# A change to a kernel

A Trainium2 kernel in raw Bass. Each change is traced through the code before it is run; then its result is given, and at the end why.

## The inputs

From the reference program:

~~~python
kernel_name = 'mk_xattn_ffn_d1_seqx_r4_9fed02'
~~~

The reference program's inputs, by name, type and shape:

~~~text
x: float32 [2, 1024, 256]
ctx_1024: float32 [2, 77, 256]
L0_xattn_Wq: float32 [256, 512]
L0_xattn_Wk: float32 [256, 512]
L0_xattn_Wv: float32 [256, 512]
L0_xattn_Wo: float32 [512, 256]
L0_xattn_bo: float32 [256]
L0_ffn_Wg: float32 [16, 256]
L0_ffn_We_gate: float32 [16, 128, 256]
L0_ffn_We_up: float32 [16, 128, 256]
L0_ffn_We_down: float32 [16, 256, 128]
L0_ffn_Ws_gate: float32 [512, 256]
L0_ffn_Ws_up: float32 [512, 256]
L0_ffn_Ws_down: float32 [256, 512]
L0_ffn_Wsg: float32 [1, 256]
~~~

## The kernel

This version passes the check below. Parts that the changes do not touch are left out, as marked.

~~~python
from contextlib import ExitStack
import concourse.bass as bass
from concourse import mybir
ALU = mybir.AluOpType
ACT = mybir.ActivationFunctionType
AX = mybir.AxisListType.X
F32 = mybir.dt.float32
F32R = mybir.dt.float32r
BF16 = mybir.dt.bfloat16
I32 = mybir.dt.int32
U32 = mybir.dt.uint32
P = 128
BANK = 512
XS_RING = 8
YS_RING = 4
LN_EPS = 1e-5
RSQRT_MAGIC = 0x5F3759DF
NEWTON = 3
# ... lines 19 to 25 stand in the diff
    PAIRS = INNER // P
    M = ctx_t.shape[1] // B
    H = 2 * PAIRS
    HM = H * M
    HALF = HM // 2
    HH = H // 2
    KEYS = [min(P, HM - c) for c in range(0, HM, P)]
    KC = len(KEYS)
    SCALE = float(INNER // H) ** -0.5
    TB = N // P
    T = B * TB
    E = w_expert.shape[0]
    EW = w_expert.shape[2]
    NR = w_router.shape[1]
    SJ = w_shared_out.shape[0] // P
    SHID = SJ * P
    G4 = 4
    GT = G4 * P
    SG = 2
    ST = SG * P
# ... lines 46 to 49 left out
    SCORE_W = NR + 1
# ... lines 51 to 53 left out
    LOOP0, LOOP1 = 4, T - 4
    with ExitStack() as ctx:
        def sb(name, shape, dt=F32):
            return ctx.enter_context(nc.sbuf_tensor(name, shape, dt))
        def psum(name, shape):
            return ctx.enter_context(nc.psum_tensor(name, shape, F32))
        def sem(name):
            return ctx.enter_context(nc.semaphore(name))
        x_all = sb("x_all", [P, T, D])
        xn2_all = sb("xn2_all", [P, T, XW])
        x2t_high = sb("x2t_high", [P, KD, T * P], F32R)
        with ExitStack() as early:
            def early_sb(name, shape, dt=F32):
                return early.enter_context(nc.sbuf_tensor(name, shape, dt))
            vt_all = early_sb("vt_all", [P, PAIRS * B * KC * P])
            attn_w = early_sb("attn_w", [P, 4, KD * INNER])
            kt_sb = early_sb("kt_sb", [P, PAIRS, B, 2, M])
            ctx_sb = early_sb("ctx_sb", [P, KD, B * M])
            bo_sb = early_sb("bo_sb", [1, D])
            head0 = early_sb("head0", [1, P])
            early_sb("unused", [P, KD * 2 * SHID - PAIRS * B * 2 * M - (KD * B * M + 7) // 8 * 8 - D - P])
            g_high = early_sb("g_high", [P, B, KD, HM], F32R)
            vo_sb = early_sb("vo_sb", [P, B, KC, D])
            ws_raw = early_sb("ws_raw", [P, KD * 2 * SHID + SJ * D])
            g_low = early_sb("g_low", [P, B, KD, HM], F32R)
            filler = early_sb("filler", [P, D])
        low = sb("low", [P, KD * T * P + SJ * D], F32R)
        hs = sb("hs", [P, 2, 2, SJ, ST], F32R)
        wsi_low = sb("wsi_low", [P, KD, 2 * SHID], F32R)
        expert_bufs = sb("expert_bufs", [P, B * KD * HM + B * KC * D])
        we_sb = sb("we_sb", [P, E, EW])
        wr_sb = sb("wr_sb", [P, KD, NR])
        wr_high = sb("wr_high", [P, KD, NR], F32R)
        wr_low = sb("wr_low", [P, KD, NR], F32R)
        wsi_high = sb("wsi_high", [P, KD, 2 * SHID], F32R)
        wso_high = sb("wso_high", [P, SJ, D], F32R)
        ident = sb("ident", [P, P])
        stats = sb("stats", [P, T, 6])
# ... lines 92 to 97 stand in the diff
        var2 = sb("var2", [P, 2])
# ... lines 99 to 105 stand in the diff
        smax = sb("smax", [P, 2, H])
        ssum = sb("ssum", [P, 2, H])
        srec = sb("srec", [P, 2, H])
        probs = sb("probs", [P, 2, HM])
        pt_sb = sb("pt_sb", [P, KC, P])
        th = sb("th", [P, 2, ST])
        ga = sb("ga", [P, 2, ST])
        hp = sb("hp", [P, 2, ST])
        lg = sb("lg", [P, T, NR])
        lg2 = sb("lg2", [P, T, E])
        eq = sb("eq", [P, T, E])
        oh1 = sb("oh1", [P, T, E])
        oh2 = sb("oh2", [P, T, E])
        top1 = sb("top1", [P, T])
        top2 = sb("top2", [P, T])
        pick = sb("pick", [P, T])
# ... lines 122 to 128 left out
        before = sb("before", [P, E, E])
# ... lines 130 to 146 left out
        turned = psum("turned", [P, 2, BANK])
        result = psum("result", [P, 2, BANK])
        turned_flat = turned[:, :, :].rearrange("p a n -> p (a n)")
        result_x = result[:, 0, 0:D]
        vt_sb = vt_all[:, :].rearrange("p (j b c) -> p j b c", j=PAIRS, b=B)
# ... lines 152 to 156 left out
        gk, xt = (g_high, g_low), (xt_high, xt_low)
        NI = KD * 2 * SHID
        SPLIT = 512
        ws_slices = []
        for c in range(0, NI + SJ * D, SPLIT):
            parts = [w.rearrange("p a b -> p (a b)") for w in
                     ((wsi_high[:, :, :], wsi_low[:, :, :]) if c < NI else (wso_high[:, :, :], wso_low))]
            at = c if c < NI else c - NI
            ws_slices.append((ws_raw[:, c:c + SPLIT], parts[HIGH][:, at:at + SPLIT], parts[LOW][:, at:at + SPLIT]))
        ws_slices.append(tuple(w[:, :, :].rearrange("p k n -> p (k n)") for w in (wr_sb, wr_high, wr_low)))
        SPLITS = [range(n * len(ws_slices) // LOOP0, (n + 1) * len(ws_slices) // LOOP0) for n in range(LOOP0)]
        at = [0]
        def part(n, size):
            view = expert_bufs[:, at[0]:at[0] + n * size].rearrange("p (n c) -> p n c", n=n)
            at[0] += n * size
            return view
        xs, ys = part(XS_RING, XW), part(YS_RING, D)
        xst = part(2, KD * P).rearrange("p n (k c) -> p n k c", k=KD)
# ... lines 175 to 180 stand in the diff
        wqt_sb = attn_w[:, 2, :].rearrange("p (j n) -> p j n", j=PAIRS)
        wo_sb = attn_w[:, 3, :].rearrange("p (j n) -> p j n", j=PAIRS)
# ... lines 183 to 189 stand in the diff
            pos_set experts_set weights_set scattered first_sent rows_set head0_set
            ws_high_set ws_split x2t_low_set shared_in_ps tanh_set ga_set hp_set hs_high_set hs_set down_in_ps shared_added
            xst_in_ps xst_set gu_in_ps eth_set ega_set eh_set eht_in_ps eht_set y_in_ps ys_set
# ... lines 193 to 198 stand in the diff
        results_in = [[sem(f"{c}_in{q}") for c in ("first", "second")] for q in range(T // G4)]
        def g_ps(n):
            return quad[:, min(n, 1), :, :] if n < 2 * KD - 1 else result[:, :, :]
        def vt_ps(j):
            return (turned if j < 2 else result)[:, j % 2, 0:B * M]
        def vo_ps(n):
            return (turned if n % 2 else result)[:, 0, 0:D]
        def rows(ap):
            return ap.rearrange("b (p t) d -> p b t d", p=P)
        def tile_loop(eng, body):
            with eng.Fori(0, (LOOP1 - LOOP0) // 2) as i:
                for c in range(2):
                    body(i * 2 + (LOOP0 + c), c)
        ELOOP = (ET - 3) // XS_RING * XS_RING
        def expert_steps(eng, step):
            for t in range(XS_RING):
                step(t, t, 0, t // YS_RING, True)
            with eng.Fori(1, ELOOP // XS_RING) as i:
                for c in range(XS_RING):
                    step(i * XS_RING + c, c, i, i * (XS_RING // YS_RING) + c // YS_RING, False)
            for t in range(ELOOP, ET):
                step(t, t % XS_RING, t // XS_RING, t // YS_RING, True)
        def apart(eng):
            eng.wait_ge(S["filler_set"], 1)
        block = ctx.enter_context(nc.Block())
        @block.sync
        def _(sp):
# ... lines 226 to 231 stand in the diff
                b, tb = c * G4 // TB, c * G4 % TB
                sp.dma_start(x_all[:, c * G4:(c + 1) * G4, :], rows(x)[:, b, tb:tb + G4, :]).then_inc(x_in[c], 16)
            sp.dma_start(wr_sb[:, :, :], w_router.rearrange("(k p) n -> p k n", p=P)).then_inc(S["wr_in"], 16)
            sp.dma_start(ws_raw[:, 0:NI].rearrange("p (k n) -> p k n", k=KD), w_shared_in.rearrange("(k p) n -> p k n", p=P)).then_inc(S["ws_in"], 16)
            sp.dma_start(ws_raw[:, NI:].rearrange("p (j n) -> p j n", j=SJ), w_shared_out.rearrange("(j p) n -> p j n", p=P)).then_inc(S["ws_in"], 16)
            sp.wait_ge(S["filler_set"], 2)
# ... lines 238 to 246 stand in the diff
            sp.wait_ge(S["scores_in_ps"], T)
            sp.wait_ge(S["rows_filled"], 32)
            SHARE = E // (T - LOOP1)
            we_rows = w_expert.rearrange("e p n -> p e n")
            for t in range(LOOP1, T):
                save(t, t % 2)
                share = slice((t - LOOP1) * SHARE, (t - LOOP1 + 1) * SHARE)
                sp.dma_start(we_sb[:, share, :], we_rows[:, share, :]).then_inc(S["we_in"], 16)
            sp.wait_ge(S["scattered"], 16 * 2 * T)
            for t in range(XS_RING):
                sp.dma_start(xs[:, t, :], xs_dram[t * P:(t + 1) * P, :]).then_inc(xs_in[t], 16)
            def load(t, c, i, r, static):
                if not static or t + XS_RING < ET:
                    sp.wait_ge(ys_sent[c % YS_RING], (r + 1) * 16)
                    sp.dma_start(xs[:, c, :], xs_dram[bass.ds((t + XS_RING) * P, P), :]).then_inc(xs_in[c], 16)
            for t in range(XS_RING):
                load(t, t, 0, t // YS_RING, True)
            with sp.Fori(1, ELOOP // XS_RING - 1) as i:
# ... lines 265 to 268 left out
            for slot in range(YS_RING):
                sp.wait_ge(ys_sent[slot], 16 * len(range(slot, ET, YS_RING)))
            for q in range(T // G4):
                for c, buf in enumerate((first, second)):
                    sp.dma_start(buf[:, q * G4:(q + 1) * G4, :],
# ... lines 274 to 277 left out
            for n, (t, size) in enumerate(stores):
                sp.wait_ge(S["combined"], n + 1)
                b, tb = t // TB, t % TB
                sp.dma_start(out_rows[:, b, tb:tb + size, :], x_all[:, t:t + size, :]).then_inc(S["out_stored"], 16)
            sp.wait_ge(S["out_stored"], 16 * len(stores))
        @block.gpsimd
        def _(pool):
# ... lines 285 to 290 left out
            pool.memset(ident[:, :], 0.0).then_inc(S["ident_cleared"], 1)
# ... lines 292 to 295 left out
            pool.affine_select(out=ident[:, :], in_=ident[:, :], compare_op=ALU.not_equal, fill=1.0, base=0,
# ... lines 297 to 302 left out
            def newton(t, par):
                v, hv, y, w = (z[:, par:par + 1] for z in (var2, half2, rstd2, newton2))
                pool.wait_ge(S["guess2_set"], t + 1)
                for s in range(NEWTON):
                    pool.tensor_tensor(w, y, y, ALU.mult)
                    if s == 0:
                        pool.tensor_scalar(hv, v, -0.5, None, ALU.mult)
                    pool.drain()
                    pool.tensor_scalar(w, w, hv, 1.5, ALU.mult, ALU.add)
                    pool.drain()
                    last = pool.tensor_tensor(y, y, w, ALU.mult)
                    if s < NEWTON - 1:
                        pool.drain()
                last.then_inc(S["rstd2_set"], 1)
            def normalize(t, par):
                pool.wait_ge(S["recip_set"], t + 1)
                p3 = probs[:, par, :].rearrange("p (h m) -> p h m", h=H)
                pool.tensor_tensor(p3, p3, srec[:, par, :].unsqueeze(2).to_broadcast([P, H, M]),
                                   ALU.mult).then_inc(S["probs_set"], 1)
            def split_low(n):
                raw, high, rest = ws_slices[n]
                pool.wait_ge(S["ws_high_set"], n + 1)
                pool.tensor_tensor(rest, raw, high.bitcast(F32), ALU.subtract).then_inc(S["ws_split"], 1)
            normalize(0, 0)
            pool.wait_ge(S["vo_in_ps"], B * KC)
            def step(t, par, static=False):
# ... lines 329 to 332 left out
                if static and t < LOOP0:
                    for n in SPLITS[t]:
                        split_low(n)
            for t in range(LOOP0):
                step(t, t % 2, True)
            tile_loop(pool, step)
            for t in range(LOOP1, T + 1):
# ... lines 340 to 357 left out
            for c in range(2):
# ... lines 359 to 367 left out
                for t in range(T):
                    pool.indirect_dma_start(xs_dram, bass.IndirectOffsetOnAxis(pos[:, c, t:t + 1], 0),
                                            xn2_all[:, t, :], None).then_inc(S["scattered"], 16)
            for t in range(ET):
                pool.wait_ge(S["ys_set"], t + 1)
                pool.indirect_dma_start(results_dram, bass.IndirectOffsetOnAxis(xs[:, t % XS_RING, D:D + 1].bitcast(U32), 0),
# ... lines 374 to 381 left out
        def _(pe):
            mm, transpose = nc.tensor.matmul, nc.tensor.transpose
            def kv_t(w, ps_of, ready):
                for j in range(PAIRS):
                    for k in range(KD):
                        last = mm(ps_of(j), w[:, k, j * P:(j + 1) * P], ctx_sb[:, k, :],
                                  start=(k == 0), stop=(k == KD - 1))
                    last.then_inc(ready, 1)
            def fold_q(n):
# ... lines 391 to 394 left out
                    pe.wait_ge(S["vo_set"], KC)
                for j in range(PAIRS):
                    c = (j % 2) * 2 * M
                    last = mm(g_ps(n)[:, j // 2, c:c + 2 * M], wqt_sb[:, j, k * P:(k + 1) * P],
                              kt_sb[:, j, b, :, :].rearrange("p a m -> p (a m)"), start=True, stop=True)
                last.then_inc(S["g_in_ps"], 1)
            def fold_o(b, slices=range(KC)):
                for c in slices:
                    n = b * KC + c
                    if n >= 2:
                        pe.wait_ge(S["vo_set"], n - 1)
                    pairs = [j for j in range(PAIRS) if j * 2 * M < c * P + KEYS[c] and (j + 1) * 2 * M > c * P]
                    for j in pairs:
                        last = mm(vo_ps(n)[0:KEYS[c], :], vt_sb[:, j, b, c * P:c * P + KEYS[c]], wo_sb[:, j, :],
                                  start=(j == pairs[0]), stop=(j == pairs[-1] and c > 0))
# ... lines 410 to 424 stand in the diff
                    pe.wait_ge(S["shifted"], t - 1)
                for half in range(2):
                    for k in range(KD):
                        for a, b in PASSES:
                            last = mm(quad[:, par, half, 0:HALF], xt[a][:, par, k, :],
                                      gk[b][:, t // TB, k, half * HALF:(half + 1) * HALF],
                                      start=(k == 0 and (a, b) == PASSES[0]), stop=(k == KD - 1 and (a, b) == PASSES[-1]))
                last.then_inc(S["scores_in_ps"], 1)
            def turn_probs(t, par, static=False):
# ... lines 434 to 441 stand in the diff
            def attend(t, par, static=False):
                pe.wait_ge(S["pt_set"], t + 1)
                if not static or t >= 1:
                    pe.wait_ge(S["x2_set"], t)
                for c in range(KC):
                    last = mm(result_x, pt_sb[0:KEYS[c], c, :], vo_sb[0:KEYS[c], t // TB, c, :],
                              start=(c == 0), stop=(c == KC - 1))
                last.then_inc(S["attn_in_ps"], 1)
            def turn_xn2(t, par, static=False):
                pe.wait_ge(S["xn2_set"], t + 1)
                if not static or t >= 1:
                    pe.wait_ge(S["x2t_low_set"], t)
                for k in range(KD):
                    last = transpose(result[:, 1, k * P:(k + 1) * P], xn2[:, par, k * P:(k + 1) * P], ident[:, :])
                last.then_inc(S["xn2t_in_ps"], 1)
            pe.wait_ge(S["kv_w_in"], 32)
# ... lines 458 to 464 stand in the diff
            pe.wait_ge(S["vt_set"], 2 * PAIRS)
            pe.wait_ge(S["wo_in"], 16)
            pe.wait_ge(S["bo_in"], 16)
# ... lines 468 to 480 stand in the diff
            pe.wait_ge(S["g_set"], B * KD)
            fold_o(1)
            pe.wait_ge(S["vo_set"], B * KC)
            def step(t, par, static=False, meanwhile=None):
                turn_probs(t, par, static)
                if meanwhile:
# ... lines 487 to 494 stand in the diff
            def logits(g):
                pe.wait_ge(S["x2t_low_set"], G4 * (g + 1))
                if g >= 2:
                    pe.wait_ge(S["lt_set"], g - 1)
                for k in range(KD):
                    for a, b in PASSES:
                        last = mm(quad[0:NR, 1, g % 2, :], wr[a][:, k, :], x2t[b][:, k, g * GT:(g + 1) * GT],
                                  start=(k == 0 and (a, b) == PASSES[0]), stop=(k == KD - 1 and (a, b) == PASSES[-1]))
                last.then_inc(S["lt_in_ps"], 1)
            def turn_logits(g):
                pe.wait_ge(S["lt_set"], g + 1)
                for t in range(G4 * g, G4 * (g + 1)):
                    last = transpose(turned[:, 0, t * SCORE_W:t * SCORE_W + NR], lt_sb[:, t * P:(t + 1) * P], ident[0:NR, 0:NR])
                last.then_inc(S["logits_in_ps"], 1)
            def shared_in(g, slices=range(SJ)):
                for j in slices:
# ... lines 511 to 513 left out
                    for half in range(2):
                        c = half * SHID + j * P
                        for k in range(KD):
                            for a, b in PASSES:
                                last = mm(quad[:, n % 4 // 2, n % 2, half * ST:(half + 1) * ST], wsi[a][:, k, c:c + P],
                                          x2t[b][:, k, g * ST:(g + 1) * ST],
                                          start=(k == 0 and (a, b) == PASSES[0]), stop=(k == KD - 1 and (a, b) == PASSES[-1]))
                    last.then_inc(S["shared_in_ps"], 1)
            def shared_out(g):
                pe.wait_ge(S["hs_set"], (g + 1) * SJ)
                for t in range(SG):
# ... lines 525 to 527 left out
                    for j in range(SJ):
                        for a, b in PASSES:
                            last = mm(result[:, t % 2, 0:D], hs[:, g % 2, a, j, t * P:(t + 1) * P], wso[b][:, j, :],
                                      start=(j == 0 and (a, b) == PASSES[0]), stop=(j == SJ - 1 and (a, b) == PASSES[-1]))
                    last.then_inc(S["down_in_ps"], 1)
            for t in range(LOOP0):
                step(t, t % 2, True)
            tile_loop(pe, step)
            for t in range(LOOP1, T - 1):
                step(t, t % 2, True)
            pe.wait_ge(S["ws_split"], len(ws_slices))
            pe.wait_ge(S["shifted"], T)
# ... lines 540 to 555 left out
            ranks = turned[:, 1, 0:T * E]
            mm(ranks, earlier[:, :], picked[:, :, :].rearrange("p t e -> p (t e)"), start=True, stop=False)
            for t in range(T - 1):
                later = T - 1 - t
                last = mm(turned[:, 1, (t + 1) * E:T * E].rearrange("p (t e) -> p t e", e=E), ones[:, :],
                          picked[:, t, :].unsqueeze(1).to_broadcast([P, later, E]), start=False, stop=(t == T - 2))
            last.then_inc(S["ranks_in_ps"], 1)
# ... lines 563 to 568 left out
            def weights_at(t):
                return pe.value_load(expert_off[0:1, bass.ds(t, 1)], min_val=0, max_val=(E - 1) * EW)
            def turn_xs(t, slot, par, load_no):
                pe.wait_ge(xs_in[slot], load_no * 16)
                for k in range(KD):
                    last = transpose(turned[:, par, k * P:(k + 1) * P], xs[:, slot, k * P:(k + 1) * P], ident[:, :])
                last.then_inc(S["xst_in_ps"], 1)
            def expert_in(t, par, off):
                pe.wait_ge(S["xst_set"], t + 1)
                for k in range(KD):
                    last = mm(quad[:, 0, par, 0:2 * P], xst[:, par, k, :], we_flat[:, bass.ds(off + k * 2 * P, 2 * P)],
                              start=(k == 0), stop=(k == KD - 1))
                last.then_inc(S["gu_in_ps"], 1)
            def turn_h(t, par):
                pe.wait_ge(S["eh_set"], t + 1)
                transpose(quad[:, 1, par, 0:P], eh[:, par, :], ident[:, :]).then_inc(S["eht_in_ps"], 1)
            def expert_out(t, par, off, static=False):
# ... lines 586 to 588 left out
                mm(result[:, par, 0:D], eht[:, par, :], we_flat[:, bass.ds(off + KD * 2 * P, D)],
                   start=True, stop=True).then_inc(S["y_in_ps"], 1)
            pe.wait_ge(S["experts_set"], 1)
            pe.wait_ge(S["we_in"], 16 * (T - LOOP1))
# ... lines 593 to 608 left out
                if not static or t + 2 < ET:
                    expert_in(t + 2, c % 2, offs[c + 2])
                if not static or t + 3 < ET:
                    offs[c + 3] = weights_at(t + 3)
                expert_out(t, c % 2, offs[c], static)
                if c == XS_RING - 1:
                    for n in range(3):
                        nc.regs_mov(carried[n], offs[XS_RING + n])
            expert_steps(pe, expert_step)
            pe.wait_ge(S["ys_set"], ET)
            for g in range(NG_FIRST, NG):
                shared_in(g)
            for g in range(NG_FIRST, NG):
                shared_out(g)
        @block.scalar
        def _(act):
# ... lines 625 to 630 stand in the diff
                for a in range(2):
                    q = slice(a * P // 2, (a + 1) * P // 2)
                    at = (2 * j + a) * M
                    copy(vt_sb[q, j, :, at:at + M],
                         vt_ps(j)[q, :].rearrange("p (b m) -> p b m", b=B)).then_inc(S["vt_set"], 1)
            def g_out(n):
                act.wait_ge(S["g_in_ps"], n + 1)
# ... lines 638 to 654 stand in the diff
            vo_out(1)
            xt_out(0, 0, True)
# ... lines 657 to 662 stand in the diff
            xt_out(2, 0, True)
            g_out(3)
            for c in range(KC):
                vo_out(KC + c)
            def pt_out(t):
                act.wait_ge(S["pt_in_ps"], t + 1)
                copy(pt_sb[:, 0:KC - 1, :].rearrange("p c k -> p (c k)"), turned[:, 0, :])
                copy(pt_sb[0:KEYS[-1], KC - 1, :], turned[0:KEYS[-1], 1, 0:P]).then_inc(S["pt_set"], 1)
            def xn2t_out(t):
                act.wait_ge(S["xn2t_in_ps"], t + 1)
                copy(x2t_high[:, :, bass.ds(t * P, P)],
                     result[:, 1, 0:KD * P].rearrange("p (k c) -> p k c", k=KD)).then_inc(S["xn2t_set"], 1)
            def step(t, par, static=False):
                pt_out(t)
                if not static or t + 1 < T:
                    exps(t + 1, 1 - par)
                if not static or t + 3 < T:
                    xt_out(t + 3, 1 - par, static)
                if not static or t >= 2:
                    xn2t_out(t - 2)
                if static and t < LOOP0:
                    for n in SPLITS[t]:
                        split_high(n)
            def split_high(n):
                raw, high, _ = ws_slices[n]
                if n == 0:
                    act.wait_ge(S["ws_in"], 32)
                    act.wait_ge(S["wr_in"], 16)
                copy(high, raw).then_inc(S["ws_high_set"], 1)
# ... lines 692 to 697 stand in the diff
            for t in range(LOOP1, T):
                step(t, t % 2, True)
            def shared_tanh(n):
                act.wait_ge(S["shared_in_ps"], n + 1)
                if n >= 2:
                    act.wait_ge(S["ga_set"], n - 1)
                nc.scalar.activation(th[:, n % 2, :], quad[:, n % 4 // 2, n % 2, 0:ST], ACT.Tanh,
                                     scale=0.5).then_inc(S["tanh_set"], 1)
            def hs_high(n):
                g, j = n // SJ, n % SJ
                act.wait_ge(S["hp_set"], n + 1)
                if g >= 2:
                    act.wait_ge(S["down_in_ps"], (g - 1) * SG)
                copy(hs[:, g % 2, HIGH, j, :], hp[:, n % 2, :]).then_inc(S["hs_high_set"], 1)
            logits_out(0)
            logits_out(1)
# ... lines 714 to 726 left out
            nc.scalar.activation(tgate[:, :], lg[:, :, E], ACT.Tanh, scale=0.5).then_inc(S["tgate_set"], 1)
            nc.scalar.activation(egap[:, :], gap[:, :], ACT.Exp).then_inc(S["egap_set"], 1)
# ... lines 729 to 732 left out
            def xst_out(t, par, static=False):
# ... lines 734 to 736 left out
                copy(xst[:, par, :, :].rearrange("p k c -> p (k c)"), turned[:, par, 0:D]).then_inc(S["xst_set"], 1)
            def expert_tanh(t, par, static=False):
# ... lines 739 to 741 left out
                nc.scalar.activation(eth[:, par, :], quad[:, 0, par, 0:P], ACT.Tanh,
                                     scale=0.5).then_inc(S["eth_set"], 1)
            def y_out(t, c, r, static):
# ... lines 745 to 747 left out
                nc.scalar.activation(ys[:, c % YS_RING, :], result[:, c % 2, 0:D], ACT.Copy,
                                     scale=xs[:, c, D + 1:D + 2]).then_inc(S["ys_set"], 1)
# ... lines 750 to 767 left out
        def _(dve):
# ... lines 769 to 779 left out
            for j in range(PAIRS):
                dve.wait_ge(S["kt_in_ps"], j + 1)
                for a in range(2):
                    q = slice(a * P // 2, (a + 1) * P // 2)
                    v.tensor_copy(kt_sb[q, j, :, a, :],
                                  quad[q, j // 2, j % 2, 0:B * M].rearrange("p (b m) -> p b m", b=B)).then_inc(S["kt_set"], 1)
            def norm1_stats(t0, t1):
                for t in range(t0, t1):
                    if t % G4 == 0:
                        dve.wait_ge(x_in[t // G4], 16)
                    ins = v.bn_stats(stats[:, t, :], x_all[:, t, :])
                return ins
            def norm1(t0, t1, stats_end):
                linked(stats_end)
                for t in range(t0, t1):
                    ins = v.bn_aggr(moments1[:, t, :], stats[:, t, :])
                linked(ins)
                va, y, w = (z[:, t0:t1] for z in (var1, rstd1, newton1))
                linked(v.tensor_scalar(va, moments1[:, t0:t1, 1], LN_EPS, None, ALU.add))
                linked(v.tensor_scalar(w.bitcast(I32), va.bitcast(I32), 1, None, ALU.logical_shift_right))
                linked(v.tensor_scalar(y.bitcast(I32), w.bitcast(I32), -1.0, float(RSQRT_MAGIC), ALU.mult, ALU.add))
                for _ in range(NEWTON):
# ... lines 802 to 813 stand in the diff
                v.tensor_tensor(half(g_low), g_ps(n)[:, :, 0:HALF], half(g_high).bitcast(F32),
                                ALU.subtract).then_inc(S["g_set"], 1)
# ... lines 816 to 822 stand in the diff
                v.tensor_reduce(smax[:, par, :].rearrange("p (a h) -> p a h", a=2),
                                quad[:, par, :, 0:HALF].rearrange("p a (h m) -> p a h m", h=HH), AX,
                                ALU.max).then_inc(S["max_found"], 1)
            def shift(t, par, static=False):
                dve.wait_ge(S["max_found"], t + 1)
                if not static or t >= 2:
                    dve.wait_ge(S["pt_in_ps"], t - 1)
                v.tensor_tensor(probs[:, par, :].rearrange("p (a h m) -> p a h m", a=2, h=HH),
                                quad[:, par, :, 0:HALF].rearrange("p a (h m) -> p a h m", h=HH),
                                smax[:, par, :].rearrange("p (a h) -> p a h", a=2).unsqueeze(3).to_broadcast([P, 2, HH, M]),
                                ALU.subtract).then_inc(S["shifted"], 1)
            def sums(t, par):
                dve.wait_ge(S["exps_set"], t + 1)
                v.tensor_reduce(ssum[:, par, :], probs[:, par, :].rearrange("p (h m) -> p h m", h=H), AX,
                                ALU.add).then_inc(S["summed"], 1)
            def invert(t, par):
# ... lines 839 to 850 stand in the diff
            maxima(0, 0)
            shift(0, 0, True)
            g_rest(2)
            sums(0, 0)
            norm1_stats(2 * G4, 2 * G4 + 2)
            invert(0, 0)
            norm1_stats(2 * G4 + 2, T - 2)
            xt_rest(2, 0)
            g_rest(3)
            norm1(G4, T, norm1_stats(T - 2, T))
            def residual(t):
                dve.wait_ge(S["attn_in_ps"], t + 1)
                v.tensor_tensor(x_all[:, t, :], result_x, x_all[:, t, :], ALU.add).then_inc(S["x2_set"], 1)
            def norm2_stats(t):
                apart(dve)
                dve.wait_ge(S["x2_set"], t + 1)
                v.bn_stats(stats2[:, :], x_all[:, t, :]).then_inc(S["stats2_set"], 1)
# ... lines 868 to 879 left out
            def norm2_guess(t, par):
                dve.wait_ge(S["halved2_set"], t + 1)
                v.tensor_scalar(rstd2[:, par:par + 1].bitcast(I32), newton2[:, par:par + 1].bitcast(I32), -1.0,
                                float(RSQRT_MAGIC), ALU.mult, ALU.add).then_inc(S["guess2_set"], 1)
            def apply2(t, par, static=False):
                dve.wait_ge(S["rstd2_set"], t + 1)
                if not static or t >= 2:
                    dve.wait_ge(S["xn2t_in_ps"], t - 1)
                    dve.wait_ge(xn2_saved[par], 8 * (t - par))
                v.tensor_scalar(xn2[:, par, :], x_all[:, t, :], moments2[:, par, 0:1], rstd2[:, par:par + 1],
                                ALU.subtract, ALU.mult).then_inc(S["xn2_set"], 1)
            def x2t_rest(t):
                dve.wait_ge(S["xn2t_set"], t + 1)
                tile = bass.ds(t * P, P)
                v.tensor_tensor(x2t_low[:, :, tile], result[:, 1, 0:KD * P].rearrange("p (k c) -> p k c", k=KD),
                                x2t_high[:, :, tile].bitcast(F32), ALU.subtract).then_inc(S["x2t_low_set"], 1)
            def step(t, par, static=False):
                other = 1 - par
                softmax = not static or t + 1 < T
                second = not static or 1 <= t <= T
# ... lines 900 to 907 stand in the diff
                    residual(t - 1)
                if not static or 3 <= t <= T:
                    x2t_rest(t - 3)
                if second:
                    norm2_stats(t - 1)
                if softmax:
                    sums(t + 1, other)
                if second:
                    norm2_moments(t - 1, other)
                if softmax:
                    invert(t + 1, other)
                if second:
                    norm2_var(t - 1, other)
                if ahead:
                    xt_rest(t + 3, other)
                if second:
                    norm2_halve(t - 1, other)
                if not static or t >= 2:
                    apply2(t - 2, par, static)
                if second:
                    norm2_guess(t - 1, other)
            for t in range(LOOP0):
                step(t, t % 2, True)
            tile_loop(dve, step)
# ... lines 932 to 936 left out
            def gate_h(n):
                dve.wait_ge(S["tanh_set"], n + 1)
                v.scalar_tensor_tensor(ga[:, n % 2, :], th[:, n % 2, :], 1.0, quad[:, n % 4 // 2, n % 2, 0:ST], ALU.add,
                                       ALU.mult).then_inc(S["ga_set"], 1)
            def up_h(n):
# ... lines 942 to 945 left out
                v.tensor_tensor(hp[:, n % 2, :], ga[:, n % 2, :], quad[:, n % 4 // 2, n % 2, ST:2 * ST],
                                ALU.mult).then_inc(S["hp_set"], 1)
            def hs_rest(n):
# ... lines 949 to 952 left out
                v.tensor_tensor(hs[:, g % 2, LOW, j, :], hp[:, n % 2, :], hs[:, g % 2, HIGH, j, :].bitcast(F32),
                                ALU.subtract).then_inc(S["hs_set"], 1)
            for t in range(LOOP1, T + 1):
# ... lines 956 to 965 left out
            linked(v.tensor_copy(lg[:, :, :], turned[:, 0, 0:T * SCORE_W].rearrange("p (t n) -> p t n", n=SCORE_W)[:, :, 0:NR]))
            dve.wait_ge(S["consts_set"], 5)
            def choose(l, top, oh, n):
                linked(v.tensor_reduce(top, l, AX, ALU.max))
                linked(v.tensor_tensor(eq[:, :, :], l, te(top), ALU.is_equal))
                linked(v.tensor_tensor(eq[:, :, :], eq[:, :, :], first_rank, ALU.mult))
# ... lines 972 to 978 left out
            marked(v.scalar_tensor_tensor(lg2[:, :, :], oh1[:, :, :], MASKED, lg[:, :, 0:E], ALU.mult, ALU.add))
# ... lines 980 to 982 left out
            v.tensor_tensor(gap[:, :], top2[:, :], top1[:, :], ALU.subtract).then_inc(S["gaps_set"], 1)
# ... lines 984 to 989 left out
            linked(v.tensor_scalar(gap[:, :], egap[:, :], 2.0, 2.0, ALU.mult, ALU.add))
            linked(v.reciprocal(w12[:, 0, :], gap[:, :]))
            v.tensor_tensor(w12[:, 1, :], w12[:, 0, :], egap[:, :], ALU.mult).then_inc(S["weights_set"], 1)
# ... lines 993 to 1001 left out
            marked(v.tensor_tensor(lg2[:, 0:E, :], before[:, :, :], ntiles[:, :].unsqueeze(1).to_broadcast([P, E, E]), ALU.mult))
# ... lines 1003 to 1007 left out
            marked(v.tensor_scalar(base_row[:, :], base[:, :], float(P), None, ALU.mult))
            up_h(5)
            wait_marked()
            linked(v.tensor_tensor(lg2[:, :, :], turned[:, 1, 0:T * E].rearrange("p (t e) -> p t e", e=E),
                                   base_row[:, :].unsqueeze(1).to_broadcast([P, T, E]), ALU.add))
            for c, oh in enumerate((oh1, oh2)):
                linked(v.tensor_tensor(eq[:, :, :], oh[:, :, :], lg2[:, :, :], ALU.mult))
# ... lines 1015 to 1020 left out
            linked(v.tensor_scalar(sgate[:, :], tgate[:, :], 0.25, 0.25, ALU.mult, ALU.add))
            def add_shared(t):
                dve.wait_ge(S["down_in_ps"], t + 1)
                v.scalar_tensor_tensor(x_all[:, t, :], result[:, t % 2, 0:D], sgate[:, t:t + 1],
                                       x_all[:, t, :], ALU.mult, ALU.add).then_inc(S["shared_added"], 1)
            def experts_of_tiles():
# ... lines 1027 to 1030 left out
                linked(v.tensor_scalar(ewf[:, :], ewf[:, :], float(E - 1), float(EW), ALU.min, ALU.mult))
# ... lines 1032 to 1043 left out
            def expert_h(t, par, static=False):
                dve.wait_ge(S["eth_set"], t + 1)
                v.scalar_tensor_tensor(ega[:, par, :], eth[:, par, :], 1.0, quad[:, 0, par, 0:P], ALU.add,
                                       ALU.mult).then_inc(S["ega_set"], 1)
# ... lines 1048 to 1050 left out
                v.tensor_tensor(eh[:, par, :], ega[:, par, :], quad[:, 0, par, P:2 * P], ALU.mult).then_inc(S["eh_set"], 1)
# ... lines 1052 to 1063 left out
            def combine(t, size, results):
                v.tensor_tensor(x_all[:, t:t + size, :], x_all[:, t:t + size, :], results[:, t:t + size, :],
# ... lines 1066 to 1080 left out
            v.tensor_tensor(x_all[:, T - G4:T, :], x_all[:, T - G4:T, :], first[:, T - G4:T, :], ALU.add).then_inc(S["first_added"], 1)
            dve.wait_ge(results_in[ADDED][1], 16)
            dve.wait_ge(S["first_added"], 1)
            combine(T - G4, G4 // 2, second)
            combine(T - G4 // 2, G4 // 2, second)
def kernel(**inputs):
    import numpy as np
    import concourse.bacc as bacc
    from concourse.bass_utils import run_bass_kernel_spmd
    a = {k: np.asarray(v) for k, v in inputs.items()}
    x, c = a["x"], a["ctx_1024"]
    B, N, D = x.shape
    M = c.shape[1]
    gate, up, down = a["L0_ffn_We_gate"], a["L0_ffn_We_up"], a["L0_ffn_We_down"]
    E, HID, _ = gate.shape
    KD = D // P
    gu = np.concatenate([gate, up], axis=1).transpose(0, 2, 1).reshape(E, KD, P, 2 * HID)
# ... lines 1098 to 1103 stand in the diff
        "wq_t": a["L0_xattn_Wq"].T,
        "wo": a["L0_xattn_Wo"],
        "bo": a["L0_xattn_bo"],
        "w_router": np.concatenate([a["L0_ffn_Wg"], a["L0_ffn_Wsg"]], axis=0).T,
        "w_expert": w_expert,
        "w_shared_in": np.concatenate([a["L0_ffn_Ws_gate"], a["L0_ffn_Ws_up"]], axis=0).T,
        "w_shared_out": a["L0_ffn_Ws_down"].T,
    }
    nc = bacc.Bacc("TRN2", target_bir_lowering=False, num_devices=1)
    named, args = {}, []
    for name, v in arrays.items():
        v = np.ascontiguousarray(v)
        named[f"in_{name}"] = v
        args.append(nc.dram_tensor(f"in_{name}", v.shape, mybir.dt.from_np(v.dtype), kind="ExternalInput").ap())
    args.append(nc.dram_tensor("out_x", (B, N, D), F32, kind="ExternalOutput").ap())
    build(nc, *args)
    r = run_bass_kernel_spmd(nc, [named], core_ids=[0])
    return r.results[0]["out_x"]
~~~

## The check

Each version is built for the chip and then run in the instruction-level simulator with its race detector on. The run must end, and the outputs must be finite and agree with the reference within bounds. A version can fail by a data race, a semaphore race, a deadlock, NaN or inf, wrong values, a read of memory that it has not written, or a refusal by the build. The simulator fills memory that was never written with NaN and refuses most reads of bytes that still belong to an earlier tile.

## Change 1, to the kernel above

~~~diff
--- before.py
+++ after.py
@@ -19,7 +19,7 @@
 MASKED = -3.0e38
 HIGH, LOW = 0, 1
 PASSES = ((HIGH, HIGH), (HIGH, LOW), (LOW, HIGH))
-def build(nc, x, ctx_t, wk, wv, wq_t, wo, bo, w_router, w_expert, w_shared_in, w_shared_out, out):
+def build(nc, x, x_t, ctx_t, wk, wv, wq_t, wo, bo, w_router, w_expert, w_shared_in, w_shared_out, out):
     B, N, D = x.shape
     KD = D // P
     INNER = wk.shape[1]
@@ -92,6 +92,8 @@
         moments1 = sb("moments1", [P, T, 2])
         var1 = sb("var1", [P, T])
         rstd1 = sb("rstd1", [P, T])
+        exp_scale = sb("exp_scale", [P, T])
+        wq_mean = sb("wq_mean", [P, PAIRS])
         newton1 = sb("newton1", [P, T])
         stats2 = sb("stats2", [P, 6])
         moments2 = sb("moments2", [P, 2, 2])
@@ -99,7 +101,7 @@
         half2 = sb("half2", [P, 2])
         rstd2 = sb("rstd2", [P, 2])
         newton2 = sb("newton2", [P, 2])
-        xn1 = sb("xn1", [P, 2, D])
+        xt_raw = sb("xt_raw", [P, 2, KD * P])
         xt_high = sb("xt_high", [P, 2, KD, P], F32R)
         xt_low = sb("xt_low", [P, 2, KD, P], F32R)
         xn2 = sb("xn2", [P, 2, D])
@@ -175,6 +177,7 @@
         eth, ega, eh, eht = part(2, P), part(2, P), part(2, P), part(2, P)
         first = xn2_all[:, :, 0:D]
         spare = th[:, 0, 0:ET * (XW - D)].rearrange("p (t c) -> p t c", t=ET)
+        wq_spare = th[:, 0, :]
         lt_sb = expert_bufs[0:NR, 0:T * P]
         wk_sb = attn_w[:, 0, :].rearrange("p (k n) -> p k n", k=KD)
         wv_sb = attn_w[:, 1, :].rearrange("p (k n) -> p k n", k=KD)
@@ -183,7 +186,7 @@
         names = """kv_w_in wv_in wq_in wo_in bo_in wr_in ws_in we_in rows_filled filler_set blocks_cleared
             ident_cleared ident_set kt_in_ps kt_set vt_in_ps vt_set g_in_ps g_high_set g_set vo_in_ps vo_set
             dve_link pool_link consts_set
-            xn1_set xt_in_ps xt_high_set xt_set scores_in_ps max_found shifted exps_set summed recip_set probs_set
+            rstd1_set wq_mean_set wq_set xt_high_set xt_set scores_in_ps max_found shifted exps_set summed recip_set probs_set
             pt_in_ps pt_set attn_in_ps x2_set stats2_set moments2_set var2_set halved2_set guess2_set
             rstd2_set xn2_set xn2t_in_ps xn2t_set
             lt_in_ps lt_set logits_in_ps picked_set picked_t_set ranks_in_ps counts_in_ps gaps_set egap_set tgate_set
@@ -193,6 +196,7 @@
             choices_added first_added combined out_stored""".split()
         S = {n: sem(n) for n in names}
         x_in = [sem(f"x_in{c}") for c in range(T // G4)]
+        xt_in = [sem(f"xt_in{c}") for c in range(2)]
         xn2_saved = [sem(f"xn2_saved{c}") for c in range(2)]
         xs_in = [sem(f"xs_in{c}") for c in range(XS_RING)]
         ys_sent = [sem(f"ys_sent{c}") for c in range(YS_RING)]
@@ -226,6 +230,8 @@
             sp.dma_start(ctx_sb[:, :, :], ctx_t.rearrange("(k p) m -> p k m", p=P)).then_inc(S["kv_w_in"], 16)
             sp.dma_start(wk_sb[:, :, :], wk.rearrange("(k p) n -> p k n", p=P)).then_inc(S["kv_w_in"], 16)
             sp.dma_start(wqt_sb[:, :, :], wq_t.rearrange("(j p) n -> p j n", p=P)).then_inc(S["wq_in"], 16)
+            for t in range(2):
+                sp.dma_start(xt_raw[:, t, :], x_t[:, t, :]).then_inc(xt_in[t], 16)
             sp.dma_start(wv_sb[:, :, :], wv.rearrange("(k p) n -> p k n", p=P)).then_inc(S["wv_in"], 16)
             sp.dma_start(wo_sb[:, :, :], wo.rearrange("(j p) n -> p j n", p=P)).then_inc(S["wo_in"], 16)
             for c in range(1, T // G4):
@@ -238,9 +244,19 @@
             xs_rows = xs_dram.rearrange("(r p) d -> p r d", p=P)
             sp.dma_start(xs_rows[:, :, 0:D], filler[:, :].unsqueeze(1).to_broadcast([P, ET, D])).then_inc(S["rows_filled"], 16)
             sp.dma_start(xs_rows[:, :, D:XW], spare[:, :, :]).then_inc(S["rows_filled"], 16)
+            def load_xt(t, par):
+                sp.wait_ge(S["xt_set"], t - 1)
+                sp.dma_start(xt_raw[:, par, :], x_t[:, bass.ds(t, 1), :].rearrange("p t c -> p (t c)")).then_inc(xt_in[par], 16)
             def save(t, par):
+                if isinstance(t, int):
+                    if t + 4 < T:
+                        load_xt(t + 4, par)
+                else:
+                    load_xt(t + 4, par)
                 sp.wait_ge(S["xn2_set"], t + 1)
                 sp.dma_start(xn2_all[:, t, 0:D], xn2[:, par, :]).then_inc(xn2_saved[par], 16)
+            for t in range(2, 4):
+                load_xt(t, t % 2)
             for t in range(LOOP0):
                 save(t, t % 2)
             tile_loop(sp, save)
@@ -410,15 +426,6 @@
                     if c == 0:
                         last = mm(vo_ps(n)[0:KEYS[c], :], head0[:, :], bo_sb[:, :], start=False, stop=True)
                     last.then_inc(S["vo_in_ps"], 1)
-            def turn_x(t, par, static=False):
-                pe.wait_ge(S["xn1_set"], t + 1)
-                if not static or t >= 3:
-                    pe.wait_ge(S["pt_set"], t - 2)
-                if static and 1 <= t < 3:
-                    pe.wait_ge(S["xt_set"], t)
-                for k in range(KD):
-                    last = transpose(turned[:, 1, (k + 1) * P:(k + 2) * P], xn1[:, par, k * P:(k + 1) * P], ident[:, :])
-                last.then_inc(S["xt_in_ps"], 1)
             def scores(t, par, static=False):
                 pe.wait_ge(S["xt_set"], t + 1)
                 if not static or t >= 2:
@@ -434,8 +441,6 @@
                 pe.wait_ge(S["probs_set"], t + 1)
                 if not static or t >= 1:
                     pe.wait_ge(S["pt_set"], t)
-                if not static or t + 2 < T:
-                    pe.wait_ge(S["xt_set"], t + 3)
                 for c in range(KC):
                     last = transpose(turned_flat[0:KEYS[c], c * P:(c + 1) * P], probs[:, par, c * P:c * P + KEYS[c]], ident[:, :])
                 last.then_inc(S["pt_in_ps"], 1)
@@ -458,7 +463,7 @@
             kv_t(wk_sb, lambda j: quad[:, j // 2, j % 2, 0:B * M], S["kt_in_ps"])
             pe.wait_ge(S["wv_in"], 16)
             kv_t(wv_sb, vt_ps, S["vt_in_ps"])
-            pe.wait_ge(S["wq_in"], 16)
+            pe.wait_ge(S["wq_set"], PAIRS)
             pe.wait_ge(S["kt_set"], 2 * PAIRS)
             fold_q(0)
             fold_q(1)
@@ -468,13 +473,10 @@
             pe.wait_ge(S["head0_set"], 1)
             fold_o(0, range(2))
             pe.wait_ge(S["ident_set"], 1)
-            turn_x(0, 0, True)
-            turn_x(1, 1, True)
             pe.wait_ge(S["g_set"], KD)
             scores(0, 0, True)
             fold_q(2)
             fold_o(0, range(2, KC))
-            turn_x(2, 0, True)
             fold_q(3)
             pe.wait_ge(S["g_set"], KD + 1)
             scores(1, 1, True)
@@ -487,8 +489,6 @@
                     meanwhile()
                 if not static or t + 2 < T:
                     scores(t + 2, par, static)
-                if not static or t + 3 < T:
-                    turn_x(t + 3, 1 - par, static)
                 attend(t, par, static)
                 if not static or t >= 2:
                     turn_xn2(t - 2, par, static)
@@ -625,6 +625,14 @@
             copy = nc.scalar.copy
             act.dma_start(x_all[:, 0:G4, :], rows(x)[:, 0, 0:G4, :]).then_inc(x_in[0], 16)
             act.dma_start(bo_sb[:, :], bo.unsqueeze(0)).then_inc(S["bo_in"], 16)
+            act.wait_ge(S["wq_in"], 16)
+            for j in range(PAIRS):
+                nc.scalar.activation(wq_spare, wqt_sb[:, j, :], ACT.Copy, scale=-1.0 / D,
+                                     accum_out=wq_mean[:, j:j + 1]).then_inc(S["wq_mean_set"], 1)
+            act.wait_ge(S["wq_mean_set"], PAIRS)
+            for j in range(PAIRS):
+                nc.scalar.activation(wqt_sb[:, j, :], wqt_sb[:, j, :], ACT.Identity,
+                                     bias=wq_mean[:, j:j + 1]).then_inc(S["wq_set"], 1)
             act.wait_ge(S["blocks_cleared"], 2)
             for j in range(PAIRS):
                 act.wait_ge(S["vt_in_ps"], j + 1)
@@ -638,17 +646,18 @@
                 copy(g_high[:, n // KD, n % KD, :].rearrange("p (a c) -> p a c", a=2),
                      g_ps(n)[:, :, 0:HALF]).then_inc(S["g_high_set"], 1)
             def xt_out(t, par, static=False):
-                act.wait_ge(S["xt_in_ps"], t + 1)
+                act.wait_ge(xt_in[par], 8 * (t - par) + 16)
                 if not static or t >= 2:
                     act.wait_ge(S["scores_in_ps"], t - 1)
-                copy(xt_high[:, par, :, :].rearrange("p k c -> p (k c)"), turned[:, 1, P:P + D]).then_inc(S["xt_high_set"], 1)
+                copy(xt_high[:, par, :, :].rearrange("p k c -> p (k c)"), xt_raw[:, par, :]).then_inc(S["xt_high_set"], 1)
             def vo_out(n):
                 act.wait_ge(S["vo_in_ps"], n + 1)
                 b, c = n // KC, n % KC
                 copy(vo_sb[0:KEYS[c], b, c, :], vo_ps(n)[0:KEYS[c], :]).then_inc(S["vo_set"], 1)
             def exps(t, par, static=False):
                 act.wait_ge(S["shifted"], t + 1)
-                nc.scalar.activation(probs[:, par, :], probs[:, par, :], ACT.Exp, scale=SCALE).then_inc(S["exps_set"], 1)
+                nc.scalar.activation(probs[:, par, :], probs[:, par, :], ACT.Exp,
+                                     scale=exp_scale[:, bass.ds(t, 1)]).then_inc(S["exps_set"], 1)
             g_out(0)
             g_out(1)
             vo_out(0)
@@ -657,6 +666,7 @@
             xt_out(1, 1, True)
             g_out(2)
             vo_out(2)
+            act.wait_ge(S["rstd1_set"], 1)
             exps(0, 0)
             for c in range(3, KC):
                 vo_out(c)
@@ -692,6 +702,7 @@
             def logits_out(g):
                 act.wait_ge(S["lt_in_ps"], g + 1)
                 copy(lt_sb[:, g * GT:(g + 1) * GT], quad[0:NR, 1, g % 2, :]).then_inc(S["lt_set"], 1)
+            act.wait_ge(S["rstd1_set"], 2)
             for t in range(LOOP0):
                 step(t, t % 2, True)
             tile_loop(act, step)
@@ -802,12 +813,7 @@
                     linked(v.tensor_tensor(w, y, y, ALU.mult))
                     linked(v.scalar_tensor_tensor(w, w, -0.5, va, ALU.mult, ALU.mult))
                     linked(v.scalar_tensor_tensor(y, w, 1.5, y, ALU.add, ALU.mult))
-            def apply1(t, par, static=False):
-                if not static or t >= 2:
-                    dve.wait_ge(S["xt_in_ps"], t - 1)
-                tt = bass.ds(t, 1)
-                v.tensor_scalar(xn1[:, par, :], x_all[:, t, :], moments1[:, t, 0:1], rstd1[:, tt],
-                                ALU.subtract, ALU.mult).then_inc(S["xn1_set"], 1)
+                v.tensor_scalar(exp_scale[:, t0:t1], y, SCALE, None, ALU.mult).then_inc(S["rstd1_set"], 1)
             def g_rest(n):
                 dve.wait_ge(S["g_high_set"], n + 1)
                 half = lambda w: w[:, n // KD, n % KD, :].rearrange("p (a c) -> p a c", a=2)
@@ -816,7 +822,7 @@
             def xt_rest(t, par):
                 dve.wait_ge(S["xt_high_set"], t + 1)
                 flat = lambda w: w[:, par, :, :].rearrange("p k c -> p (k c)")
-                v.tensor_tensor(flat(xt_low), turned[:, 1, P:P + D], flat(xt_high).bitcast(F32),
+                v.tensor_tensor(flat(xt_low), xt_raw[:, par, :], flat(xt_high).bitcast(F32),
                                 ALU.subtract).then_inc(S["xt_set"], 1)
             def maxima(t, par):
                 dve.wait_ge(S["scores_in_ps"], t + 1)
@@ -839,12 +845,9 @@
                 dve.wait_ge(S["summed"], t + 1)
                 v.reciprocal(srec[:, par, :], ssum[:, par, :]).then_inc(S["recip_set"], 1)
             norm1(0, G4, norm1_stats(0, G4))
-            apply1(0, 0, True)
+            xt_rest(0, 0)
             g_rest(0)
-            apply1(1, 1, True)
             g_rest(1)
-            xt_rest(0, 0)
-            apply1(2, 0, True)
             norm1_stats(G4, G4 + 2)
             xt_rest(1, 1)
             norm1_stats(G4 + 2, G4 + 4)
@@ -900,8 +903,6 @@
                 ahead = not static or t + 3 < T
                 if softmax:
                     maxima(t + 1, other)
-                if ahead:
-                    apply1(t + 3, other, static)
                 if softmax:
                     shift(t + 1, other, static)
                 if second:
@@ -1098,6 +1099,7 @@
     w_expert = np.concatenate([gu[:, k] for k in range(KD)] + [down.transpose(0, 2, 1)], axis=2)
     arrays = {
         "x": x,
+        "x_t": x.reshape(B, P, N // P, KD, P).transpose(4, 0, 2, 3, 1).reshape(P, B * N // P, D),
         "ctx_t": c.transpose(2, 0, 1).reshape(D, B * M),
         "wk": a["L0_xattn_Wk"],
         "wv": a["L0_xattn_Wv"],
~~~

### Trace

1. Hunks in order.
- `build` gains `x_t`.
- New SBUF `exp_scale [P,T]` and `wq_mean [P,PAIRS]`.
- `xn1` is replaced by `xt_raw`, of equal size.
- `wq_spare = th[:, 0, :]`.
- Semaphores `rstd1_set`, `wq_mean_set`, `wq_set` replace `xn1_set` and `xt_in_ps`. `xt_in[2]` is added.
- SP loads tiles 0 and 1 of `x_t`, then 2 and 3 after the filler DMAs, then `t + 4` inside `save`.
- PE loses `turn_x` and its waits, and `fold_q` now follows `wq_set`.
- ACT centres `wqt_sb`, `xt_out` reads `xt_raw`, and `exps` takes a pointer scale.
- DVE loses `apply1`, writes `exp_scale`, and `xt_rest` reads `xt_raw`.
- The host builds the transposed `x_t`.

2. Shapes. `fold_q(0..3)` and the wait `g_set >= B * KD` fit B=2, KD=2. `n < 2 * KD - 1` then sends n=3 to `result`. So D=256. `wqt_sb[:, j, :]` has KD*P = 256 columns and `th[:, 0, :]` has ST = 256, so the shapes match. The added SBUF is T + PAIRS words per partition, which is small.

3. Is the algebra right? Each row of `wqt_sb` runs over D. Copy with scale -1/D and the accumulator output gives minus the row mean. Identity with that bias centres the row, and x·(w − mean w) equals (x − mean x)·w. The factor rstd is positive and per token, so it can move past the maximum into `scale=exp_scale`, whose value is rstd times SCALE. The wait `wq_mean_set >= PAIRS` stands between accumulator write and bias read, which closes the same-engine read-after-write.

4. Host layout. `rows` maps token p*TB + t to partition p. `x.reshape(B, P, N // P, KD, P)` has axes (b, p, t, k, c), and `transpose(4, 0, 2, 3, 1)` gives (c, b, t, k, p). Reshaping to (P, T, D) puts feature c of chunk k on partition c and tokens along the row, as `xt[a][:, par, k, :]` needs.

5. `exp_scale` before use. `norm1(0, G4, ...)` fills columns 0..3 and raises `rstd1_set` to 1, and ACT waits for 1 before `exps(0, 0)`. The second `norm1` raises it to 2, and ACT waits for 2 before its steps, so `exps(1)` onward is covered. The last Newton write is `linked`, so `y` is settled before it is scaled.

6. Ring reuse of `xt_raw`. `load_xt(t)` waits `xt_set >= t - 1`, meaning `xt_rest(t-2)` has finished. That step followed `xt_high_set`, so the ACT read is over too. `xt_out` waits `8 * (t - par) + 16`: t=0 gives 16, t=2 gives 32, t=5 with par=1 gives 48. The previous load of a slot was already consumed, so only one DMA per semaphore is in flight. The full multiple of 16 is what the Trainium skill's DMA page requires. The overwrites are ordered.

7. `xt_high` and `xt_low` reuse. ACT waits `scores_in_ps >= t - 1`, so `scores(t-2)` has ended before the copy, and DVE follows through `xt_high_set`. The removed PE wait on `xt_set` in `turn_probs` protected `turned` bank 1, which no longer holds x. `pt_out` and `turn_probs` still exchange `pt_in_ps` and `pt_set`.

8. `wq_spare` against `spare`. Both lie in `th[:, 0, ...]`. ACT writes all 256 columns after `wq_in`. SP reads the leading ones in the `rows_filled` DMA after `filler_set >= 2`. Does something order them? The lines that write `spare` and increment `filler_set` are left out. They predate `wq_set`, though a transitive path through an older semaphore could exist. No printed line shows one, so this remains a possible race.

9. Does SP load early enough? SP executes its waits in order. After tiles 0 and 1 it issues `load_xt(2)` once `xt_set >= 1` and `load_xt(3)` once `xt_set >= 2`. DVE runs `xt_rest(0,0)` and `xt_rest(1,1)` in its prologue, so both go. Then come the static calls of `save`:
- `save(0, 0)`: `load_xt(4, 0)` waits `xt_set >= 3`, then SP waits `xn2_set >= 1`.
- `save(1, 1)`: `load_xt(5, 1)` waits `xt_set >= 4`, then SP waits `xn2_set >= 2`.

Load 5 therefore stands behind `xn2_set >= 1`.

10. The consumers. DVE `step(t)` runs `xt_rest(t + 3, other)`, then `norm2_halve`, then `apply2(t - 2, ...)`.
- Step 0: `xt_rest(3)` needs load 3, which is issued. No `apply2`.
- Step 1: `xt_rest(4)` needs load 4, issued at the head of `save(0)`; `xt_set >= 3` was met by `xt_rest(2)`. No `apply2`, since t < 2.
- Step 2: `xt_rest(5, 1)` comes first and waits `xt_high_set >= 6`. `apply2(0)`, the first increment of `xn2_set`, comes after it.

11. Who raises `xt_high_set` to 6? ACT step 2 calls `xt_out(5, 1)`, which waits `xt_in[1] >= 48`. Loads 1 and 3 have given 32, and the third 16 comes only from load 5. The chain is: SP before load 5 waits for `xn2_set` 1; that needs DVE `apply2(0)`; that is behind DVE `xt_rest(5)`; that needs ACT `xt_out(5)`; that needs load 5. The cycle closes.

12. Does another place increment `xn2_set` or issue load 5? The printed text has one `xn2_set` increment, in `apply2`, and one source of load 5, `save(1)`. T exceeds 5, because `LOOP0, LOOP1 = 4, T - 4` encloses a pipelined loop, so `ahead` holds at t=2. Earlier code did not have this tie: DVE's own `apply1` fed PE and SP only saved results. The loads run one tile too late for a lookahead of three against an `xn2_set` that lags by two.

13. Weighing. Layout, scaling and ring protection hold. The `th` overlap could be reported earlier, but it rests on unseen lines. The cycle at tile 5 holds on every schedule, since the SP, ACT and DVE streams are all in order. The forecast is a hang in step 2 of the main phase.

Verdict before the run: it deadlocks (chance of passing: 3 in 100).

### Result

The version failed with a data race.

~~~text
RaceCondition: Single-core race (core 0)
WRITE(th) without proper synchronization with prior op READ(th) that updates rows_filled to 32, but this WRITE only waited on rows_filled >= 0. The prior op is SDMA packets on HWDGE queue of SP (qSPDynamicHW) engines 0,1,2,3,4,5,6,7,8,9,10,11,12,13,14,15 (#14 on engine 0).
Prior Instruction I-67 :  SP DMACopy out=[dt.float32@tokens_by_expert_set+256:[[260, 128], [33280, 47], [1, 4]]] in=[dt.float32@th_set:[[512, 128], [4, 47], [1, 4]]] queue=qSPDynamicHW mode=Copy oob_is_err=True cce_op=AluOpType.bypass single_packet=False ant_dge_precooked=True  update:S[rows_filled]+=16
Current Instruction I-3056 : ACT Activation wait:S[wq_in]>=16 out=[dt.float32@th_set:[[512, 128], [1, 256]], dt.float32@wq_mean_set:[[4, 128], [1, 1]]] in=[dt.float32@attn_w_set+2048:[[4096, 128], [1, 256]], 0, -0.00390625, 0] func=ActivationFunctionType.Copy  update:S[wq_mean_set]++1
~~~

## Trying a fix

Step 8 found it: I-3056, waiting only on `wq_in`, writes 256 columns of `th`; I-67 reads 47*4 of them and raises `rows_filled` to 32. The scratch needs the other half, with its four rewrites ordered. Steps 9 to 11's cycle remains, so loads must lead saves by one more tile.

~~~diff
--- before.py
+++ after.py
@@ -178,5 +178,5 @@
         first = xn2_all[:, :, 0:D]
         spare = th[:, 0, 0:ET * (XW - D)].rearrange("p (t c) -> p t c", t=ET)
-        wq_spare = th[:, 0, :]
+        wq_spare = th[:, 1, :]
         lt_sb = expert_bufs[0:NR, 0:T * P]
         wk_sb = attn_w[:, 0, :].rearrange("p (k n) -> p k n", k=KD)
@@ -249,16 +249,16 @@
                 sp.dma_start(xt_raw[:, par, :], x_t[:, bass.ds(t, 1), :].rearrange("p t c -> p (t c)")).then_inc(xt_in[par], 16)
             def save(t, par):
-                if isinstance(t, int):
-                    if t + 4 < T:
-                        load_xt(t + 4, par)
-                else:
-                    load_xt(t + 4, par)
                 sp.wait_ge(S["xn2_set"], t + 1)
                 sp.dma_start(xn2_all[:, t, 0:D], xn2[:, par, :]).then_inc(xn2_saved[par], 16)
+            def load_save(t, par):
+                load_xt(t + 4, par)
+                save(t - 1, 1 - par)
             for t in range(2, 4):
                 load_xt(t, t % 2)
-            for t in range(LOOP0):
-                save(t, t % 2)
-            tile_loop(sp, save)
+            load_xt(4, 0)
+            for t in range(1, LOOP0):
+                load_save(t, t % 2)
+            tile_loop(sp, load_save)
+            save(LOOP1 - 1, (LOOP1 - 1) % 2)
             sp.wait_ge(S["scores_in_ps"], T)
             sp.wait_ge(S["rows_filled"], 32)
@@ -628,4 +628,6 @@
             act.wait_ge(S["wq_in"], 16)
             for j in range(PAIRS):
+                if j:
+                    act.wait_ge(S["wq_mean_set"], j)
                 nc.scalar.activation(wq_spare, wqt_sb[:, j, :], ACT.Copy, scale=-1.0 / D,
                                      accum_out=wq_mean[:, j:j + 1]).then_inc(S["wq_mean_set"], 1)
~~~

`th[:, 1, :]` is disjoint from `spare`. Load `t + 4` now precedes the wait for `xn2_set >= t`, which `apply2(t - 1)` meets only after `xt_rest(t + 4)`, so the cycle opens. The loop's last load is tile T - 1, and `save(LOOP1 - 1)` restores the one displaced save. Left-out users of `th` and numerical bounds remain as risks; a pass is more likely than not. Chance of passing: 77 in 100.

The patched version passed the check.

The run bears out that the race on `th` is gone and that the loads and saves run to the end; it was not run on a chip. It cures both faults. "its four rewrites" miscounts: with `PAIRS` at 4 there are four writes and three rewrites. The waits between them were not tested alone, so their need is not proven. Given up: `save(t - 1)` now stands behind `load_xt(t + 4)`, one load later.

## Why change 1 failed

The rule, from the message, is that a write must be ordered after the completion of a prior read of the same bytes. The `wq_in` DMA stands in SP's stream before the `spare` DMA, so a wait on it says nothing about that later read. In the kernel before change 1, ACT did not write `th` this early.

For the second fault: an engine that takes its waits in order must issue a load before it waits for anything that the load's own consumer precedes. Before the change no load that a save's wait depended on stood among the saves; the `we_sb` loads between the last four saves feed only the later expert stage.

A chip would be exposed too. The Trainium skill's architecture page calls unsynchronized access by independent engines a real hazard. If ACT writes after `spare` is filled and before the DMA reads it, scaled weights enter `xs_dram`. Column `D` of those rows later serves as the scatter offset for any row not overwritten. The damage on a chip is not run.

The trace in hindsight. Step 8 found the exact pair but left it "a possible race" because a path through an older semaphore "could exist". That assumption was refutable. Hunk `@@ -625,6 +625,14 @@` follows `def _(act):` directly and shows ACT's whole prefix, whose only wait is on `wq_in`. The hidden writer of `spare` cannot order a later DMA read before an ACT write that does not wait for it. Step 13 then ranked the race below the hang, though it is met in the prologue and nothing orders it on any schedule.

The cycle of steps 9 to 12 recounts correctly. Step 12's remark that earlier "SP only saved results" is too wide, since SP also loaded `we_sb` between the last four saves; the cycle does not rest on it. The first run stopped at the race, so the hang itself was never run. The patched version does not have it: `load_xt(4, 0)` comes before any save, and `load_save(1, 1)` issues load 5 before `save(0, 0)` waits on `xn2_set`.

To carry over. When a change borrows an existing buffer as early scratch, list every view of those bytes and check that each is ordered against the scratch: either the first new write comes after the view's last use, or the view's first write comes after the scratch's last use. A wait on a DMA issued before a read does not cover that read.
